# Spiking linear attention with a top-2 mixture-of-experts layer over slot tiles

A Trainium2 kernel in raw Bass, and a series of changes to it. Each change is traced through the code, then its result is given.

The kernel normalises and projects 32 token tiles into spikes, sums them with position tables, and adds the output spikes to `x`. Routing on DVE places each token's two choices in 71 slot tiles of 128 rows, and Pool scatters the rows to `slot_x`; the leftover slots hold pads. For each slot tile SP loads `ex`, PE runs the expert's matrices, ACT scales the result by `gate` into a ring of four `ey` buffers, and Pool adds it into `out` by an accumulating scatter. Counting semaphores order the engines, with `landed` giving each send the `y_out` counts to wait for. The routing and expert tables share one arena, so `place_in` offsets decide which tensors overlap.

## The inputs

The reference program's inputs, by name, type and shape:

~~~text
L0_attn_query: float32 [2, 2048, 256]
L0_attn_Wq: float32 [256, 256]
L0_attn_bq: float32 [256]
L0_attn_Wk: float32 [256, 256]
L0_attn_bk: float32 [256]
L0_attn_Wv: float32 [256, 256]
L0_attn_bv: float32 [256]
L0_attn_Wo: float32 [256, 256]
L0_attn_bo: float32 [256]
L0_attn_gq: float32 [256]
L0_attn_betaq: float32 [256]
L0_attn_gk: float32 [256]
L0_attn_betak: float32 [256]
L0_attn_gv: float32 [256]
L0_attn_betav: float32 [256]
L0_attn_go: float32 [256]
L0_attn_betao: float32 [256]
L0_attn_scale: float32 []
L0_ffn_router_w: float32 [8, 256]
L0_ffn_up_proj: float32 [8, 256, 512]
L0_ffn_down_proj: float32 [8, 256, 256]
~~~

## The kernel

This version passes the check below. Parts that the changes do not touch are left out, as marked.

~~~python
from contextlib import ExitStack
import numpy as np
import concourse.bass as bass
from concourse import mybir
F32 = mybir.dt.float32
F32R = mybir.dt.float32r
BF16 = mybir.dt.bfloat16
FP16 = mybir.dt.float16
I32 = mybir.dt.int32
ALU = mybir.AluOpType
ACT = mybir.ActivationFunctionType
AXX = mybir.AxisListType.X
P = 128
B, N, D = 2, 2048, 256
HEAD = 16
E, F = 8, 256
NT = B * N // P
NB = N // P
KC = D // P
G3, G4 = 3, 4
TOPK = 2
SLOT_TILES = (B * N * TOPK + E * (P - 1)) // P
QUADS = (SLOT_TILES - 1) // 4
SLOTS = SLOT_TILES * P
PADS = SLOTS - B * N * TOPK
PC = PADS // P
ROW = D + 4
X_CHUNKS = [(0, 4), (4, 8), (8, 16), (16, 24), (24, NT)]
RG = 4
EP = KC + 1
PIECES = E * EP
PW = 2 * F
EPS = 1e-5
BIG = 1.0e38
BELOW_ALL = -3.0e38
OFFSETS = [0, 1, -1, 2, -2, 4, -4, 8, -8]
WARM = 16
POOL_PIECES = 8
LGT_PIECE, BIAS_PIECE, RT_PIECE, XT_PIECE = 9, 13, 15, 17
XT_TILES = NT - RG
LEAD = 3
RING = 4
JUNK = 4
FREED, FREED_MORE = 14, 22
SCATTERED = 26
LATE_PIECES = {6 + 3 * k: POOL_PIECES + k for k in range(6)}
ATTENTION_PIECES = {1 + k: POOL_PIECES + 6 + k for k in range(PIECES - POOL_PIECES - 6)}
FIRST_ROWS = 14
def near_blocks(a):
    return [k for k in OFFSETS if 0 <= a + k < NB]
def spiking_moe(nc, x, w_all, w_first, router, bias, gain, beta, scale, experts, ident, ident_b, toep, far_map, far_pick,
                head_mask, before, route_const, pad_mark, out):
    with ExitStack() as ctx:
        def sem(name):
            return ctx.enter_context(nc.semaphore(name))
        slot_x = nc.dram_tensor("slot_x", (SLOTS, ROW), F32, kind="Internal").ap()
        vec_d = nc.dram_tensor("vec_d", (2, G4 * D), F32, kind="Internal").ap()
# ... lines 58 to 64 left out
        ctx.enter_context(nc.sbuf_tensor("arena", [P, room], F32))
        ends = {}
        def place_in(start):
            at = [start]
            def put(name, shape, dt=F32):
                t = nc.alloc_sbuf_tensor_at(name, shape, dt, offset=at[0])
                at[0] += int(np.prod(shape[1:])) * size[dt]
                at[0] += (-at[0]) % 64
                ends[start] = max(ends.get(start, 0), at[0])
                assert at[0] <= base + 4 * room, (name, at[0] - base - 4 * room)
                return t
            return put
        keep = place_in(base)
        thr_r = keep("thr_r", [P, G4 * D])
        bias_r = keep("bias_r", [P, D], F32R)
        wo_h = keep("wo_h", [P, KC, D], F32R)
        wo_l = keep("wo_l", [P, KC, D], F32R)
        scale_c = keep("scale_c", [P, 1])
        id_f = keep("id_f", [P, P])
        id_b = keep("id_b", [P, P], BF16)
        ones_r = keep("ones_r", [P, P], F32R)
        half_s = keep("half_s", [P, P], BF16)
        pick_s = keep("pick_s", [P, far_pick.shape[1]], BF16)
        mask_s = keep("mask_s", [P, P], BF16)
        neg_half = keep("neg_half", [P, NT])
        gate = keep("gate", [P, 4])
        half_gate = keep("half_gate", [P, 4])
        landed = keep("landed", [P, SLOT_TILES, 4], I32)
        pad_row = keep("pad_row", [P, ROW])
        last_row = keep("last_row", [P, 4])
        pos = keep("pos", [P, TOPK, NT], I32)
        owner_f = keep("owner_f", [P, SLOT_TILES])
        owner = keep("owner", [P, SLOT_TILES], I32)
        pad_i = keep("pad_i", [P, PC], I32)
        eps_c = keep("eps_c", [P, 1])
        ssq, veps, std, inv_std = (keep(n, [P, 2, 2 * G3]) for n in ("ssq", "veps", "std", "inv_std"))
        rstd = keep("rstd", [P, 2, B])
        junk = keep("junk", [P, JUNK, D], BF16)
        dest = keep("dest", [P, SLOT_TILES], I32)
        far_v = keep("far_v", [P, B * D], BF16)
        r_x = ends[base]
        xn = place_in(r_x)("xn", [P, NT, ROW])
        put = place_in(r_x)
        toep_s = put("toep_s", [P, len(OFFSETS), P], BF16)
# ... lines 109 to 111 left out
        kv = put("kv", [P, B * KC, P], FP16)
        x_more = r_x + FREED * ROW * 4
        assert (len(OFFSETS) + NB + 2 * KC * B + B * KC) * P * 2 + 2 * B * KC * P * 4 <= FREED * ROW * 4
        xo = place_in(x_more + (-x_more) % 64)("xo", [P, 4, B, D])
        assert x_more + 64 + 4 * B * D * 4 <= r_x + FREED_MORE * ROW * 4
# ... lines 117 to 144 left out
        put = place_in(r_q)
        lg2, work, first, second = (put(n, [P, NT, E]) for n in ("lg2", "work", "first", "second"))
        chosen = put("chosen", [P, NT, E], BF16)
        cnt, run_c = (put(n, [P, E, NT]) for n in ("cnt", "run_c"))
        slot_of = put("slot_of", [P, NT, E])
        best = put("best", [P, 4, NT])
        pos_f = put("pos_f", [P, TOPK, NT])
        per_e = put("per_e", [P, 8, E])
        per_i = put("per_i", [P, 2, E], I32)
        owner_w = put("owner_w", [P, SLOT_TILES, E])
        pad_w = put("pad_w", [P, PC, E])
        gwork = put("gwork", [P, 4, NT])
        pad_f = put("pad_f", [P, PC])
        rc = put("rc", [P, route_const.shape[1]])
        put = place_in(r_q + 4 * NT * E * 4 + NT * E * 2)
        first_f = put("first_f", [P, SLOT_TILES])
        landed_w = put("landed_w", [P, SLOT_TILES, 4], I32)
        assert (SLOT_TILES * 5 + 32) * 4 <= 3 * E * NT * 4
        r_a = max(ends[r_q], ends[r_v])
        put = place_in(r_a)
        w_h = put("w_h", [P, KC, G3 * D], F32R)
        w0_r = place_in(r_a + KC * G3 * D * 4)("w0_r", [P, G3 * D])
        w_l = put("w_l", [P, KC, G3 * D], F32R)
        r_e = r_a + 2 * KC * G3 * D * 4
        ew_f = put("ew_f", [P, 2, PW])
        ex = place_in(r_e)("ex", [P, 4, ROW])
        assert ends[r_e] >= ends[r_a]
        put = place_in(r_a)
        gact = put("gact", [P, 2, F])
        hid = put("hid", [P, 2, F])
        hidT_h = put("hidT_h", [P, 2, KC, P], F32R)
# ... lines 176 to 187 left out
        banks = [ctx.enter_context(nc.psum_tensor(f"bank{i}", [P, 512], F32)) for i in range(8)]
        def part(bank, h):
            return banks[bank][:, D * h:D * h + D]
# ... lines 191 to 203 left out
        o_ps = [part(6 + u, 0).bitcast(BF16) for u in range(2)]
        w_ps = [banks[4], banks[5]]
        def spk(a):
            return qT[:, a * B:(a + 1) * B, :]
        names = """vec_in bias_in const_in router_in ident_in scale_in w_in small_in toep_in
            base_in w_based row0_gone ones_in pool_set ones_set two_set two_out two_back w_summed b_summed w_signed w_halved w_parted wo_parted b_signed b_halved bias_set
            xstat_done xvar_done xrstd_done xn_done xs_ready x_turned xT_ready logitsT logitsT_set routed
            chosen_set ranked gap_set gate_exp gates_set placed pads_placed pads_marked pads_done scattered
            q_turned xh_set xl_set qT_set proj_done ssq_done std_done heron spk_done kv_done
            piece_h piece_l pool_piece far_built far_set half_summed kv_set
            ex_turned exh_set exl_set sends_begun up_done gact_done hid_done hid_turned hidh_set hidl_set down_done ey_done dest_done
            dve_order pool_order w_gone
            s_done o_done o_turned oT_set out_proj w_ssq w_var w_rstd w_spk spk_added scattered_first scattered_more gate_half gate_set landed_set""".split()
        names.append("eps_set")
        s = {n: sem(n) for n in names}
        x_in = [sem(f"x_in{c}") for c in range(len(X_CHUNKS))]
        piece_in = [sem(f"piece_in{i}") for i in range(2)]
        ex_in = [sem(f"ex_in{i}") for i in range(4)]
        y_out = [sem(f"y_out{i}") for i in range(4)]
        x_back = [sem(f"x_back{u}") for u in range(4)]
        out_done = [sem(f"out_done{u}") for u in range(4)]
        def num(i):
            return isinstance(i, int)
        def early(t, n):
            return num(t) and t < n
        def cut(ap2, start, width):
            return ap2[:, start:start + width] if num(start) else ap2[:, bass.ds(start, width)]
        def entry(t, i):
            if num(i):
                return t[:, i]
            ap = t[:, bass.ds(i, 1)]
            if len(ap.shape) == 3:
                return ap.rearrange("p a d -> p (a d)")
            return ap.rearrange("p a c d -> p (a c) d") if len(ap.shape) == 4 else ap.rearrange("p a c k d -> p (a c) k d")
        PAIR = [(0, 0), (0, 1), (0, 2), (1, 2), (1, 0), (1, 1)]
        def steps(body):
            for t in range(NT):
                body(t, t, None)
        def xT_part(t):
            if t < XT_TILES:
                return xT, t
            return (xT_v, t - XT_TILES) if t < XT_TILES + RG // 2 else (xT_q, t - XT_TILES - RG // 2)
        def xT_of(t):
            if num(t):
                where, at = xT_part(t)
                return flat2(where[:, at, :, :])
            return xT[:, bass.ds(t, 1), :, :].rearrange("p t c k -> p (t c k)")
        def piece(n, h):
            return ew[:, n, h, :] if num(n) else ew[:, bass.ds(n, 1), h, :].rearrange("p a w -> p (a w)")
        def loop(eng, n, unroll, body, peel):
            for t in range(peel):
                body(t, t)
            with eng.Fori(0, (n - peel) // unroll) as i:
                for u in range(unroll):
                    body(i * unroll + (peel + u), peel + u)
        def flat2(ap):
            return ap.rearrange("p c k -> p (c k)")
        block = ctx.enter_context(nc.Block())
        @block.sync
        def _(sp):
            for c, (lo, hi) in enumerate(X_CHUNKS):
                for b in range(B):
                    sp.dma_start(xn[:, lo + b:hi:B, 0:D], x_pairs[:, lo // B:hi // B, b, :]).then_inc(x_in[c], 16)
            sp.wait_ge(s["two_set"], 1)
            sp.dma_start(vec_d.rearrange("i (p j) -> p i j", p=P), two_col[:, :, :]).then_inc(s["two_out"], 16)
            sp.wait_ge(s["two_out"], 16)
            sp.dma_start(thr_r[:, :], vec_d[0].partition_broadcast(P)).then_inc(s["two_back"], 16)
            sp.dma_start(sgn_r[:, :], vec_d[1].partition_broadcast(P)).then_inc(s["two_back"], 16)
            def load_piece(n, u):
                if not early(n, 2):
                    sp.wait_ge(s["pool_piece"], n - 1)
                sp.dma_start(ew_f[:, u, :], entry(pieces, n)).then_inc(piece_in[u], 16)
            loop(sp, POOL_PIECES + 2, 2, lambda n, m: load_piece(n, m % 2), peel=4)
            def load_late(n):
                sp.wait_ge(s["piece_l"], n - 1 - POOL_PIECES)
                sp.dma_start(ew_f[:, n % 2, :], pieces[:, n]).then_inc(piece_in[n % 2], 16)
            for n in range(POOL_PIECES + 2, POOL_PIECES + len(LATE_PIECES)):
                load_late(n)
            sp.wait_ge(s["scattered_first"], 16 * TOPK * FREED)
            sp.dma_start(toep_s[:, :, :], toep).then_inc(s["toep_in"], 16)
            sp.dma_start(far_s[:, :], far_map).then_inc(s["toep_in"], 16)
            def load_tile(j, slot):
                if not early(j, 4):
                    sp.wait_ge(s["ex_turned"], j - 3)
                    sp.wait_ge(s["dest_done"], j - 3)
                    sp.wait_ge(s["gate_set"], j - 3)
                sp.dma_start(ex[:, slot, :], entry(slot_x_tiles, j)).then_inc(ex_in[slot], 16)
            def store_block(a):
                sp.wait_ge(s["spk_added"], a + 1)
                sp.dma_start(out_pairs[:, a], xo[:, a % 4, :, :]).then_inc(out_done[a % 4], 16)
            sp.wait_ge(s["scattered_more"], 16 * TOPK * (FREED_MORE - FREED))
            for a in range(NB):
                if a >= 4:
                    sp.wait_ge(out_done[a % 4], 16 * (a // 4))
                sp.dma_start(xo[:, a % 4, :, :], x_pairs[:, a, :, :]).then_inc(x_back[a % 4], 16)
                if a + 1 in ATTENTION_PIECES:
                    load_late(ATTENTION_PIECES[a + 1])
                if a >= 3:
                    store_block(a - 3)
                if a == FIRST_ROWS:
                    sp.wait_ge(s["scattered"], 16 * TOPK * (NT - FREED_MORE))
                    sp.wait_ge(s["pads_done"], 16 * PC)
                    sp.wait_ge(s["piece_l"], PIECES - POOL_PIECES)
                    for j in range(4):
                        load_tile(j, j)
# ... lines 309 to 317 left out
            for r in range(4):
                sp.wait_ge(y_out[r], 16 + 16 * len(range(r, SLOT_TILES, 4)))
        @block.scalar
        def _(act):
# ... lines 322 to 328 left out
            act.dma_start(second_row[:, :], ident[0:2, 1:3]).then_inc(s["bias_in"], 16)
            act.dma_start(rc[:, :], route_const).then_inc(s["const_in"], 16)
            act.dma_start(before_s[:, :], before).then_inc(s["const_in"], 16)
            act.dma_start(id_b[:, :], ident_b).then_inc(s["small_in"], 16)
# ... lines 333 to 335 left out
            def keep_xT(i):
                act.wait_ge(s["x_turned"], i + 1)
                where, at = xT_part(2 * i)
                nc.scalar.activation(where[:, at:at + 2, :, :].rearrange("p t c k -> p (t c k)"), x_ps[i % 4][:, :],
                                     ACT.Copy).then_inc(s["xT_ready"], 1)
            def keep_lgT(g):
                act.wait_ge(s["logitsT"], g + 1)
                nc.scalar.activation(lgT[:, g * RG * P:(g + 1) * RG * P], lgT_ps[g % 2][0:E, :], ACT.Copy).then_inc(s["logitsT_set"], 1)
            def sum_weights(n):
                c, g = n // G4, n % G4
                if n >= JUNK:
                    act.wait_ge(s["w_summed"], n - JUNK + 1)
                nc.scalar.activation(junk[:, n % JUNK, :], w_f[:, c, g * D:(g + 1) * D], ACT.Copy,
                                     accum_out=w_mean[:, 0, n:n + 1]).then_inc(s["w_summed"], 1)
            def sum_biases():
                act.wait_ge(s["w_summed"], KC * G4)
                nc.scalar.activation(junk[0:2, 0, :], bias_f[:, :], ACT.Copy, accum_out=b_mean[:, 0, 0:1]).then_inc(s["b_summed"], 1)
            def halve_weights(c):
                act.wait_ge(s["w_signed"], (c + 1) * G4)
                nc.scalar.activation(w_h[:, c, :], w_f[:, c, 0:G3 * D], ACT.Copy).then_inc(s["w_halved"], 1)
                nc.scalar.activation(wo_h[:, c, :], w_f[:, c, G3 * D:], ACT.Copy).then_inc(s["w_halved"], 1)
            def halve_biases():
                act.wait_ge(s["b_signed"], 1)
                nc.scalar.activation(bias_h[:, :], bias_f[:, :], ACT.Copy).then_inc(s["b_halved"], 1)
            def keep_xh(t):
                if t % RG == 0:
                    act.wait_ge(s["ones_in"], t // RG + 1)
                if t >= RING:
                    act.wait_ge(s["proj_done"], G3 * (t - RING + 1))
                nc.scalar.activation(flat2(xT_h[:, t % RING, :, :]), xT_of(t), ACT.Copy).then_inc(s["xh_set"], 1)
# ... lines 366 to 396 left out
            def keep_qT(t, m):
                act.wait_ge(s["q_turned"], t + 1)
                nc.scalar.activation(entry(qT, t), q_ps, ACT.Copy, bias=-1.0, scale=2.0).then_inc(s["qT_set"], 1)
            def squares(t, first):
                r = t // 2 % 2
                if first == JUNK:
                    act.wait_ge(s["ssq_done"], G3 * (t - 1) + 2)
                for i in (first, first + 1):
                    nc.scalar.activation(junk[:, i % JUNK, :], proj_ps[r][i], ACT.Square, accum_out=ssq[:, r, i:i + 1]).then_inc(s["ssq_done"], 1)
            def deviations(t):
                r = t // 2 % 2
                act.wait_ge(s["ssq_done"], G3 * (t + 1))
                nc.scalar.activation(std[:, r, :], ssq[:, r, :], ACT.Sqrt, scale=1.0 / D, bias=eps_c[:, 0:1]).then_inc(s["std_done"], 1)
# ... lines 410 to 440 left out
            def gate_act(j, m):
                act.wait_ge(s["up_done"], j + 1)
                if not early(j, 2):
                    act.wait_ge(s["hid_done"], j - 1)
                nc.scalar.activation(gact[:, m % 2, :], h_ps[m % 2][:, 0:F], ACT.Silu).then_inc(s["gact_done"], 1)
            def keep_exh(j, m):
                act.wait_ge(s["ex_turned"], j + 1)
                nc.scalar.activation(flat2(exT_h[:, m % 2, :, :]), ex_ps[m % 2], ACT.Copy).then_inc(s["exh_set"], 1)
            def keep_hidh(j, m):
                act.wait_ge(s["hid_turned"], j + 1)
                nc.scalar.activation(flat2(hidT_h[:, m % 2, :, :]), hT_ps[m % 2], ACT.Copy).then_inc(s["hidh_set"], 1)
            def keep_y(j, m, stored):
                act.wait_ge(s["down_done"], j + 1)
                act.wait_ge(s["gate_set"], j + 1)
                act.wait_ge(y_out[m % 4], 16 * (stored + 1) if num(stored) else stored * 16 + 16)
                nc.scalar.activation(ey[:, m % 4, :], y_ps[m % 2], ACT.Copy, scale=gate[:, m % 4:m % 4 + 1]).then_inc(s["ey_done"], 1)
            def expert(j, m, i):
                gate_act(j, m)
                if not (num(j) and j >= SLOT_TILES - 2):
                    keep_exh(j + 2, m + 2)
                if not early(j, 1):
                    keep_hidh(j - 1, m - 1)
                if not early(j, 2):
                    keep_y(j - 2, m - 2, i - 1 if m % 4 < 2 else i)
            def keep_oT(a):
                act.wait_ge(s["o_turned"], a + 1)
                if a >= 2:
                    act.wait_ge(s["out_proj"], B * (a - 1))
                nc.scalar.activation(oT[:, a % 2, :, :].rearrange("p c k -> p (c k)"), o_ps[a % 2], ACT.Copy).then_inc(s["oT_set"], 1)
            def out_squares(a):
                if a >= 2:
                    act.wait_ge(s["w_var"], a - 1)
                if a == 0:
                    act.wait_ge(s["ssq_done"], G3 * NT)
                else:
                    act.wait_ge(s["w_ssq"], B * a)
                act.wait_ge(s["out_proj"], B * (a + 1))
                for b in range(B):
                    nc.scalar.activation(junk[:, b, :], w_ps[a % 2][:, b * D:(b + 1) * D], ACT.Square,
                                         accum_out=ssq[:, a % 2, b:b + 1]).then_inc(s["w_ssq"], 1)
            for t in (NT - 4, NT - 3, NT - 2):
                keep_qT(t, t)
# ... lines 483 to 509 left out
        def _(pool):
            g = nc.gpsimd
            order = [0]
            def step(ins):
                order[0] += 1
                ins.then_inc(s["pool_order"], 1)
            def settled():
                pool.wait_ge(s["pool_order"], order[0])
            step(g.memset(neg_half[:, :], -0.5))
            g.memset(ones_b[:, :], 1.0).then_inc(s["ones_set"], 1)
            step(g.memset(pad_row[:, :], 0.0))
            step(g.memset(ones_r[:, :].bitcast(F32), 1.0))
            step(g.memset(far_v[:, :], 0.0))
            g.memset(eps_c[:, :], EPS).then_inc(s["eps_set"], 1)
            step(g.memset(half_s[:, :], 0.0))
            step(g.memset(bias_r[:, :].bitcast(F32), 0.0))
            settled()
            step(g.memset(half_s[0:NB, :], -0.5))
            settled()
            pool.dma_start(pad_row[:, D:ROW], pad_mark[:, 0:4]).then_inc(s["pads_marked"], 16)
            pool.dma_start(last_row[:, :], pad_mark[:, 4:8]).then_inc(s["pads_marked"], 16)
            def first_rstd(c):
                pool.wait_ge(s["xvar_done"], c + 1)
                cols = slice(*X_CHUNKS[c])
                g.tensor_tensor(xrstd[:, cols], xvar[:, cols], neg_half[:, cols], ALU.pow).then_inc(s["xrstd_done"], 1)
            def piece_lower(n, m):
                pool.wait_ge(s["piece_h"], n + 1)
                g.tensor_tensor(piece(n, 1), ew_f[:, m % 2, :], piece(n, 0).bitcast(F32), ALU.subtract).then_inc(s["pool_piece"], 1)
            def subtract_base(c):
                g.tensor_tensor(w_f[:, c, 0:G3 * D], w_f[:, c, 0:G3 * D], w0_r[:, :], ALU.subtract).then_inc(s["w_based"], 1)
            def set_ones(group):
                pool.wait_ge(s["logitsT"], group + 1)
                n = RG if (group + 1) * RG <= XT_TILES else RG // 2
                for t in range(0, RG, n):
                    where, at = xT_part(group * RG + t)
                    last = g.memset(where[0:1, at:at + n, 0, :], 1.0)
                last.then_inc(s["ones_in"], 1)
            first_rstd(0)
            first_rstd(1)
            pool.wait_ge(s["w_in"], 16)
            pool.wait_ge(s["base_in"], 16)
            subtract_base(1)
            pool.wait_ge(s["w_based"], 1)
            g.memset(w0_r[0:1, :], 0.0).then_inc(s["row0_gone"], 1)
            pool.wait_ge(s["row0_gone"], 1)
            subtract_base(0)
            for c in range(2, len(X_CHUNKS) - 1):
# ... lines 557 to 559 left out
            for n in range(1, POOL_PIECES):
                if n < 4:
                    set_ones(n - 1)
                if n == 4:
                    for group in range(3, NT // RG):
                        set_ones(group)
                    pool.wait_ge(s["w_halved"], 2 * KC)
                    g.tensor_tensor(wo_l[:, :, :], w_f[:, :, G3 * D:], wo_h[:, :, :].bitcast(F32), ALU.subtract).then_inc(s["wo_parted"], 1)
                piece_lower(n, n)
            def scatter(t):
                done = "scattered_first" if t < FREED else "scattered_more" if t < FREED_MORE else "scattered"
                for k in range(TOPK):
                    pool.indirect_dma_start(slot_x, bass.IndirectOffsetOnAxis(ap=pos[:, k, t:t + 1], axis=0),
                                            xn[:, t, :], None).then_inc(s[done], 16)
            def scatter_pad(c):
                pool.indirect_dma_start(slot_x, bass.IndirectOffsetOnAxis(ap=pad_i[:, c:c + 1], axis=0),
                                        pad_row[:, :], None).then_inc(s["pads_done"], 16)
            pool.wait_ge(s["placed"], 1)
            pool.wait_ge(s["gates_set"], 1)
            for t in range(SCATTERED):
                pool.wait_ge(s["proj_done"], G3 * (t + LEAD))
                scatter(t)
            def out_rstd(a):
                pool.wait_ge(s["w_var"], a + 1)
                if a >= 2:
                    pool.wait_ge(s["w_spk"], B * (a - 1))
                g.tensor_tensor(rstd[:, a % 2, 0:B], veps[:, a % 2, 0:B], neg_half[:, 0:B], ALU.pow).then_inc(s["w_rstd"], 1)
            for a in range(NB):
                out_rstd(a)
                if a < NT - SCATTERED:
                    scatter(SCATTERED + a)
                elif a == NT - SCATTERED:
                    pool.wait_ge(s["pads_placed"], 1)
                    pool.wait_ge(s["pads_marked"], 32)
                if 0 <= a - (NT - SCATTERED) < PC:
                    scatter_pad(a - (NT - SCATTERED))
            for u in range(4):
                pool.dma_start(out[B * N + u * P:B * N + (u + 1) * P, :], pad_row[:, 0:D]).then_inc(y_out[u], 16)
            pool.wait_ge(s["landed_set"], 1)
            def landings_before(j, n):
                _, counts = nc.values_load_multi_w_load_instructions(
                    landed[0:1, j:j + n, :].rearrange("p j r -> p (j r)"), engines=[mybir.EngineType.Pool],
                    min_val=16, max_val=16 * (SLOT_TILES // 4 + 2))
                return counts
            def send(j, counts):
                pool.wait_ge(s["dest_done"], j + 1)
                pool.wait_ge(s["ey_done"], j + 1)
                for r in range(4):
                    pool.wait_ge(y_out[r], counts[r])
                pool.indirect_dma_start(out, bass.IndirectOffsetOnAxis(ap=dest[:, j:j + 1], axis=0),
                                        ey[:, j % 4, :], None, compute_op=ALU.add).then_inc(y_out[j % 4], 16)
            for u in range(4):
                pool.wait_ge(out_done[u], 16 * NB // 4)
            for j in range(SLOT_TILES):
                if j % 4 == 0:
                    n = min(4, SLOT_TILES - j)
                    counts = landings_before(j, n)
                send(j, counts[j % 4 * 4:j % 4 * 4 + 4])
        @block.vector
        def _(dve):
            v = nc.vector
            order = [0]
            def step(ins):
                order[0] += 1
                return ins.then_inc(s["dve_order"], 1)
            def settled():
                dve.wait_ge(s["dve_order"], order[0])
# ... lines 627 to 669 left out
            def keep_xl(t):
                dve.wait_ge(s["xh_set"], t + 1)
                if t >= RING:
                    dve.wait_ge(s["proj_done"], G3 * (t - RING + 1))
                v.tensor_tensor(flat2(xT_l[:, t % RING, :, :]), xT_of(t), flat2(xT_h[:, t % RING, :, :]).bitcast(F32),
                                ALU.subtract).then_inc(s["xl_set"], 1)
# ... lines 676 to 707 left out
            def over_e(col):
                return col.unsqueeze(2).broadcast_to(all_te)
# ... lines 710 to 726 left out
            pick(lg2[:, :, :], best[:, 2, :], best[:, 3, :], second[:, :, :])
            v.tensor_tensor(chosen[:, :, :], first[:, :, :], second[:, :, :], ALU.add).then_inc(s["chosen_set"], 1)
            v.tensor_tensor(gwork[:, 0, :], best[:, 2, :], best[:, 0, :], ALU.subtract).then_inc(s["gap_set"], 1)
            keep_xl(2)
# ... lines 731 to 772 left out
            def rest_of_routing():
# ... lines 774 to 790 left out
                settled()
                v.tensor_copy(pad_i[:, :], pad_f[:, :]).then_inc(s["pads_placed"], 1)
            def landings():
                all_se = [P, SLOT_TILES, E]
# ... lines 795 to 804 left out
                v.tensor_scalar(landed[:, :, :], landed_w[:, :, :], 9, 4, ALU.logical_shift_right,
                                ALU.logical_shift_left).then_inc(s["landed_set"], 1)
            def keep_exl(j, m):
                dve.wait_ge(s["exh_set"], j + 1)
                v.tensor_tensor(flat2(exT_l[:, m % 2, :, :]), ex_ps[m % 2], flat2(exT_h[:, m % 2, :, :]).bitcast(F32),
                                ALU.subtract).then_inc(s["exl_set"], 1)
            heads = mask_s[:, :].unsqueeze(1).broadcast_to([P, B * KC, P])
            def piece_lower(n, m):
                dve.wait_ge(s["piece_h"], n + 1)
                v.tensor_tensor(piece(n, 1), ew_f[:, m % 2, :], piece(n, 0).bitcast(F32), ALU.subtract).then_inc(s["piece_l"], 1)
# ... lines 815 to 856 left out
            def hidden(j, m):
                dve.wait_ge(s["gact_done"], j + 1)
                v.tensor_tensor(hid[:, m % 2, :], gact[:, m % 2, :], h_ps[m % 2][:, F:2 * F], ALU.mult).then_inc(s["hid_done"], 1)
            def keep_hidl(j, m):
                dve.wait_ge(s["hidh_set"], j + 1)
                v.tensor_tensor(flat2(hidT_l[:, m % 2, :, :]), hT_ps[m % 2], flat2(hidT_h[:, m % 2, :, :]).bitcast(F32),
                                ALU.subtract).then_inc(s["hidl_set"], 1)
            def row_places(j, m, loaded):
                u = m % 4
                dve.wait_ge(ex_in[u], 16 * loaded)
                if not early(j, 4):
                    dve.wait_ge(s["ey_done"], j - 3)
                v.scalar_tensor_tensor(half_gate[:, u:u + 1], ex[:, u, D + 1:D + 2], cut(owner_f, j, 1), ex[:, u, D + 2:D + 3],
                                       ALU.is_equal, ALU.mult).then_inc(s["gate_half"], 1)
                v.tensor_scalar(cut(dest, j, 1), ex[:, u, D:D + 1], last_row[:, u:u + 1], None, ALU.min).then_inc(s["dest_done"], 1)
                dve.wait_ge(s["gate_half"], j + 1)
                v.tensor_tensor(gate[:, u:u + 1], half_gate[:, u:u + 1], ex[:, u, D + 3:ROW], ALU.add).then_inc(s["gate_set"], 1)
            def expert(j, m, i):
                hidden(j, m)
                if not (num(j) and j >= SLOT_TILES - 2):
                    keep_exl(j + 2, m + 2)
                row_places(j, m, i + 1)
                if not early(j, 1):
                    keep_hidl(j - 1, m - 1)
            def out_spike(a):
                dve.wait_ge(s["s_done"], a + 1)
                if a >= 2:
                    dve.wait_ge(s["o_turned"], a - 1)
                v.tensor_scalar(o_spk[:, a % 2, :], s_ps[a % 2][:, :], scale_c[:, 0:1], 0.5, ALU.mult, ALU.is_ge).then_inc(s["o_done"], 1)
            def out_variance(a):
                dve.wait_ge(s["w_ssq"], B * (a + 1))
                v.tensor_scalar(veps[:, a % 2, 0:B], ssq[:, a % 2, 0:B], 1.0 / D, EPS, ALU.mult, ALU.add).then_inc(s["w_var"], 1)
            def spike_out(a):
                dve.wait_ge(s["w_rstd"], a + 1)
                for b in range(B):
                    v.scalar_tensor_tensor(spk(a)[:, b, :], w_ps[a % 2][:, b * D:(b + 1) * D], rstd[:, a % 2, b:b + 1],
                                           thr_r[:, G3 * D:], ALU.mult, ALU.is_ge).then_inc(s["w_spk"], 1)
            def add_x(a):
                dve.wait_ge(x_back[a % 4], 16 * (a // 4 + 1))
                dve.wait_ge(s["w_spk"], B * (a + 1))
                both = xo[:, a % 4, :, :]
                v.tensor_tensor(both, both, spk(a), ALU.add).then_inc(s["spk_added"], 1)
            deviations(NT // 2 - 1)
            spikes(NT // 2 - 1, 0, 6)
            dve.wait_ge(s["half_summed"], 1)
            dve.wait_ge(s["scattered_first"], 16 * TOPK * FREED)
            v.tensor_tensor(kv[:, :, :], kv_ps[:, :].rearrange("p (g k) -> p g k", k=P), heads, ALU.mult).then_inc(s["kv_set"], 1)
            dve.wait_ge(s["scale_in"], 16)
# ... lines 905 to 936 left out
        def _(pe):
            mm = nc.tensor.matmul
            turn = nc.tensor.transpose
            def three(dst, a_h, a_l, b_h, b_l, first, last):
                mm(dst, a_h, b_h, start=first, stop=False)
                mm(dst, a_h, b_l, start=False, stop=False)
                return mm(dst, a_l, b_h, start=False, stop=last)
# ... lines 944 to 980 left out
            def ranks():
                pe.wait_ge(s["const_in"], 32)
                pe.wait_ge(s["ones_set"], 1)
                pe.wait_ge(s["chosen_set"], 1)
                picks = chosen[:, :, :].rearrange("p t e -> p (t e)")
                mm(rank_ps[:, 0:NT * E], before_s[:, :], picks, start=True, stop=True)
                mm(rank_ps[:, NT * E:], ones_b[:, :], picks, start=True, stop=True).then_inc(s["ranked"], 1)
            def turn_q(t, m):
                pe.wait_ge(s["spk_done"], G3 * (t + 1))
                if not early(t, 1):
                    pe.wait_ge(s["qT_set"], t)
                for c in range(KC):
                    last = turn(q_ps[:, c * P:(c + 1) * P], qk_spk[:, m % 4, 0, c * P:(c + 1) * P], id_b[:, :])
                last.then_inc(s["q_turned"], 1)
# ... lines 995 to 1006 left out
            def sum_kv(t, m):
                for c in range(KC):
                    g = (m % B) * KC + c
                    last = mm(kv_ps[:, g * P:(g + 1) * P], qk_spk[:, m % 4, 1, c * P:(c + 1) * P], cut(v_spk, t * D + c * P, P),
                              start=False, stop=False, skip_group_check=True)
                last.then_inc(s["kv_done"], 1)
            def open_kv():
                pe.wait_ge(s["placed"], 1)
                for c in range(B * KC):
                    mm(kv_ps[:, c * P:(c + 1) * P], far_v[:, 0:P], id_b[:, :], start=(c == 0), stop=False, skip_group_check=True)
# ... lines 1017 to 1031 left out
            def experts_of(j, n):
                _, es = nc.values_load_multi_w_load_instructions(
                    cut(owner[0:1, :], j, n), engines=[mybir.EngineType.PE], min_val=0, max_val=E - 1,
                    skip_runtime_bounds_check_because="a count of at most E - 1 experts' ends")
                return [ew[:, bass.ds(e * EP, EP), :, :] for e in es]
            def turn_ex(j, m, loaded):
                u = m % 4
                pe.wait_ge(ex_in[u], 16 * loaded)
                for c in range(KC):
                    last = turn(ex_ps[m % 2][:, c * P:(c + 1) * P], ex[:, u, c * P:(c + 1) * P], id_f[:, :])
                last.then_inc(s["ex_turned"], 1)
            def up_proj(j, m, w):
                u = m % 2
                pe.wait_ge(s["exl_set"], j + 1)
                for c in range(KC):
                    last = three(h_ps[u][:, :], exT_h[:, u, c, :], exT_l[:, u, c, :], w[:, c, 0, :], w[:, c, 1, :], c == 0, c == KC - 1)
                last.then_inc(s["up_done"], 1)
            def turn_hid(j, m):
                u = m % 2
                if num(j) and j < 2:
                    pe.wait_ge(s["w_spk"], B * (NB - 1 + j))
                pe.wait_ge(s["hid_done"], j + 1)
                for c in range(KC):
# ... lines 1055 to 1063 left out
            def expert(j, m, i, w, w_down):
                up_proj(j, m, w)
                if not (num(j) and j >= SLOT_TILES - 2):
                    turn_ex(j + 2, m + 2, i + 1 + (m % 4 >= 2))
                if not early(j, 2):
                    down_proj(j - 2, m - 2, w_down)
                if not early(j, 1):
                    turn_hid(j - 1, m - 1)
            def sum_far(lo, hi):
                for a in range(lo, hi):
                    lead = NB - 1 - a
                    last = mm(far_ps[:, :], pick_s[:, lead:lead + P], v_spk[:, a * B * D:(a + 1) * B * D], start=(a == 0), stop=(a == NB - 1))
                if hi == NB:
                    last.then_inc(s["far_built"], 1)
            def near_sum(a):
                if a >= 2:
                    pe.wait_ge(s["o_done"], a - 1)
                for n, k in enumerate(near_blocks(a)):
                    mm(s_ps[a % 2][:, :], toep_s[:, OFFSETS.index(k), :], v_spk[:, (a + k) * B * D:(a + k + 1) * B * D],
                       start=(n == 0), stop=False, skip_group_check=True)
            def rest_of_sum(a):
# ... lines 1085 to 1088 left out
                for b in range(B):
                    for c in range(KC):
                        g = b * KC + c
                        last = mm(dst[:, g * P:(g + 1) * P], qT[:, a * B + b, c * P:(c + 1) * P], kv[:, g, :],
                                  start=False, stop=(g == B * KC - 1), skip_group_check=True)
                last.then_inc(s["s_done"], 1)
            def turn_o(a):
                pe.wait_ge(s["o_done"], a + 1)
                if a == 0:
                    pe.wait_ge(s["qT_set"], NT)
                if a >= 2:
                    pe.wait_ge(s["oT_set"], a - 1)
                for g in range(B * KC):
                    last = turn(o_ps[a % 2][:, g * P:(g + 1) * P], o_spk[:, a % 2, g * P:(g + 1) * P], id_b[:, :])
                last.then_inc(s["o_turned"], 1)
            def project_out(a):
                pe.wait_ge(s["oT_set"], a + 1)
                if a >= 2:
                    pe.wait_ge(s["w_spk"], B * (a - 1))
                for b in range(B):
                    dst = w_ps[a % 2][:, b * D:(b + 1) * D]
                    mm(dst, ones_r[:, :], bias_r[:, :], start=True, stop=False)
                    for c in range(KC):
                        mm(dst, oT[:, a % 2, b * KC + c, :], wo_h[:, c, :], start=False, stop=False)
                        last = mm(dst, oT[:, a % 2, b * KC + c, :], wo_l[:, c, :], start=False, stop=(c == KC - 1))
                    last.then_inc(s["out_proj"], 1)
            pe.wait_ge(s["pads_placed"], 1)
            w4 = experts_of(0, 4)
# ... lines 1117 to 1163 left out
def position_tables():
# ... lines 1165 to 1178 left out
    for a in range(NB):
        near = [a + k for k in near_blocks(a)]
        for m in range(NB):
            if m not in near:
                level = np.median(blocks[a, m])
                far_map[m, a, :] = level
                for l, j in zip(*np.nonzero(blocks[a, m] - level)):
                    far_map[NB * (edges.index(int(j)) + 1) + m, a, l] += blocks[a, m, l, j] - level
    return toep, far_map.reshape(P, NB * P), far_pick
def kernel(**inputs):
# ... lines 1189 to 1191 left out
    def w(name):
        return np.asarray(inputs["L0_" + name])
    bf16 = ml_dtypes.bfloat16
    toep, far_map, far_pick = position_tables()
    no = np.arange(P)
    tile_no = np.arange(NT)
    first_token = (tile_no % B) * N + tile_no // B * P
    route_const = np.concatenate([
        np.broadcast_to(E - np.arange(E), (P, E)),
        np.broadcast_to(np.arange(E * NT) % NT > 0, (P, E * NT)),
        np.broadcast_to(np.arange(SLOT_TILES) * P, (P, SLOT_TILES)),
        np.arange(PC)[None, :] * P + no[:, None],
        first_token[None, :] + no[:, None],
    ], axis=1).astype(np.float32)
    pad_mark = np.stack([np.full(P, TOPK * B * N), np.full(P, -1), np.zeros(P), np.zeros(P), *(B * N + u * P + no for u in range(4))], axis=1)
    up = w("ffn_up_proj").reshape(E, KC, P, PW)
    down = w("ffn_down_proj").reshape(E, KC, P, D).transpose(0, 2, 1, 3).reshape(E, 1, P, KC * D)
    w_all = np.concatenate([w("attn_W" + n).T for n in "qkvo"], axis=1)
    w_first = w_all[0, 0:G3 * D].copy()
    w_all[0, 0:G3 * D] = np.concatenate([w("attn_b" + n) for n in "qkv"])
    arrays = {
        "x": w("attn_query"),
        "w_all": w_all,
        "w_first": w_first,
        "router": w("ffn_router_w").T,
        "bias": np.broadcast_to(w("attn_bo"), (2, D)),
        "gain": np.concatenate([w("attn_g" + n) for n in "qkvo"]),
        "beta": np.concatenate([w("attn_beta" + n) for n in "qkvo"]),
        "scale": w("attn_scale").reshape(1),
        "experts": np.concatenate([up, down], axis=1).reshape(PIECES, P, PW),
        "ident": np.eye(P, dtype=np.float32),
        "ident_b": np.eye(P).astype(bf16),
        "toep": toep.astype(bf16),
        "far_map": far_map.astype(bf16),
        "far_pick": far_pick.astype(bf16),
        "head_mask": (no[:, None] // HEAD == no[None, :] // HEAD).astype(bf16),
        "before": (no[:, None] < no[None, :]).astype(bf16),
        "route_const": route_const,
        "pad_mark": pad_mark.astype(np.float32),
    }
    arrays = {n: np.ascontiguousarray(a) for n, a in arrays.items()}
    nc = bacc.Bacc("TRN2", target_bir_lowering=False, num_devices=1)
    args = [nc.dram_tensor(n, a.shape, mybir.dt.from_np(a.dtype), kind="ExternalInput").ap() for n, a in arrays.items()]
    args.append(nc.dram_tensor("out", (B * N + 4 * P, D), F32, kind="ExternalOutput").ap())
    spiking_moe(nc, *args)
    return run(nc, [arrays], core_ids=[0]).results[0]["out"][0:B * N].reshape(B, N, D)
~~~

## The check

Each version is built for the chip and then run in the instruction-level simulator with its race detector on. The run must end, and the outputs must be finite and agree with the reference within bounds. A version can fail by a data race (a PSUM bank conflict among them), a semaphore race, a deadlock, NaN or inf, wrong values, a read of memory that it has not written, or a refusal by the build. The simulator fills memory that was never written with NaN and refuses most reads of bytes that still belong to an earlier tile.

## Change 1, to the kernel above

~~~diff
--- before.py
+++ after.py
@@ -91,7 +91,6 @@
         half_gate = keep("half_gate", [P, 4])
         landed = keep("landed", [P, SLOT_TILES, 4], I32)
         pad_row = keep("pad_row", [P, ROW])
-        last_row = keep("last_row", [P, 4])
         pos = keep("pos", [P, TOPK, NT], I32)
         owner_f = keep("owner_f", [P, SLOT_TILES])
         owner = keep("owner", [P, SLOT_TILES], I32)
@@ -154,12 +153,12 @@
         owner_w = put("owner_w", [P, SLOT_TILES, E])
         pad_w = put("pad_w", [P, PC, E])
         gwork = put("gwork", [P, 4, NT])
-        pad_f = put("pad_f", [P, PC])
-        rc = put("rc", [P, route_const.shape[1]])
         put = place_in(r_q + 4 * NT * E * 4 + NT * E * 2)
         first_f = put("first_f", [P, SLOT_TILES])
         landed_w = put("landed_w", [P, SLOT_TILES, 4], I32)
         assert (SLOT_TILES * 5 + 32) * 4 <= 3 * E * NT * 4
+        pad_f = put("pad_f", [P, PC])
+        rc = put("rc", [P, route_const.shape[1]])
         r_a = max(ends[r_q], ends[r_v])
         put = place_in(r_a)
         w_h = put("w_h", [P, KC, G3 * D], F32R)
@@ -213,7 +212,7 @@
             piece_h piece_l pool_piece far_built far_set half_summed kv_set
             ex_turned exh_set exl_set sends_begun up_done gact_done hid_done hid_turned hidh_set hidl_set down_done ey_done dest_done
             dve_order pool_order w_gone
-            s_done o_done o_turned oT_set out_proj w_ssq w_var w_rstd w_spk spk_added scattered_first scattered_more gate_half gate_set landed_set""".split()
+            s_done o_done o_turned oT_set out_proj w_ssq w_var w_rstd w_spk spk_added scattered_first scattered_more gate_half gate_set landed_set marks_set""".split()
         names.append("eps_set")
         s = {n: sem(n) for n in names}
         x_in = [sem(f"x_in{c}") for c in range(len(X_CHUNKS))]
@@ -279,6 +278,9 @@
                 sp.dma_start(ew_f[:, n % 2, :], pieces[:, n]).then_inc(piece_in[n % 2], 16)
             for n in range(POOL_PIECES + 2, POOL_PIECES + len(LATE_PIECES)):
                 load_late(n)
+            sp.wait_ge(s["marks_set"], 1)
+            for u in range(4):
+                sp.dma_start(out[B * N + u * P // 4:B * N + (u + 1) * P // 4, :], pad_row[0:P // 4, 0:D]).then_inc(y_out[u], 16)
             sp.wait_ge(s["scattered_first"], 16 * TOPK * FREED)
             sp.dma_start(toep_s[:, :, :], toep).then_inc(s["toep_in"], 16)
             sp.dma_start(far_s[:, :], far_map).then_inc(s["toep_in"], 16)
@@ -526,8 +528,8 @@
             settled()
             step(g.memset(half_s[0:NB, :], -0.5))
             settled()
-            pool.dma_start(pad_row[:, D:ROW], pad_mark[:, 0:4]).then_inc(s["pads_marked"], 16)
-            pool.dma_start(last_row[:, :], pad_mark[:, 4:8]).then_inc(s["pads_marked"], 16)
+            pool.sem_inc(s["marks_set"], 1)
+            pool.dma_start(pad_row[:, D:ROW], pad_mark).then_inc(s["pads_marked"], 16)
             def first_rstd(c):
                 pool.wait_ge(s["xvar_done"], c + 1)
                 cols = slice(*X_CHUNKS[c])
@@ -590,16 +592,15 @@
                     scatter(SCATTERED + a)
                 elif a == NT - SCATTERED:
                     pool.wait_ge(s["pads_placed"], 1)
-                    pool.wait_ge(s["pads_marked"], 32)
+                    pool.wait_ge(s["pads_marked"], 16)
                 if 0 <= a - (NT - SCATTERED) < PC:
                     scatter_pad(a - (NT - SCATTERED))
-            for u in range(4):
-                pool.dma_start(out[B * N + u * P:B * N + (u + 1) * P, :], pad_row[:, 0:D]).then_inc(y_out[u], 16)
             pool.wait_ge(s["landed_set"], 1)
             def landings_before(j, n):
                 _, counts = nc.values_load_multi_w_load_instructions(
                     landed[0:1, j:j + n, :].rearrange("p j r -> p (j r)"), engines=[mybir.EngineType.Pool],
-                    min_val=16, max_val=16 * (SLOT_TILES // 4 + 2))
+                    min_val=16, max_val=16 * (SLOT_TILES // 4 + 2),
+                    skip_runtime_bounds_check_because="a count of at most all tiles of one remainder and the first round")
                 return counts
             def send(j, counts):
                 pool.wait_ge(s["dest_done"], j + 1)
@@ -868,7 +869,7 @@
                     dve.wait_ge(s["ey_done"], j - 3)
                 v.scalar_tensor_tensor(half_gate[:, u:u + 1], ex[:, u, D + 1:D + 2], cut(owner_f, j, 1), ex[:, u, D + 2:D + 3],
                                        ALU.is_equal, ALU.mult).then_inc(s["gate_half"], 1)
-                v.tensor_scalar(cut(dest, j, 1), ex[:, u, D:D + 1], last_row[:, u:u + 1], None, ALU.min).then_inc(s["dest_done"], 1)
+                v.tensor_scalar(cut(dest, j, 1), ex[:, u, D:D + 1], 0.0, None, ALU.add).then_inc(s["dest_done"], 1)
                 dve.wait_ge(s["gate_half"], j + 1)
                 v.tensor_tensor(gate[:, u:u + 1], half_gate[:, u:u + 1], ex[:, u, D + 3:ROW], ALU.add).then_inc(s["gate_set"], 1)
             def expert(j, m, i):
@@ -1203,7 +1204,7 @@
         np.arange(PC)[None, :] * P + no[:, None],
         first_token[None, :] + no[:, None],
     ], axis=1).astype(np.float32)
-    pad_mark = np.stack([np.full(P, TOPK * B * N), np.full(P, -1), np.zeros(P), np.zeros(P), *(B * N + u * P + no for u in range(4))], axis=1)
+    pad_mark = np.stack([B * N + no, np.full(P, -1), np.zeros(P), np.zeros(P)], axis=1)
     up = w("ffn_up_proj").reshape(E, KC, P, PW)
     down = w("ffn_down_proj").reshape(E, KC, P, D).transpose(0, 2, 1, 3).reshape(E, 1, P, KC * D)
     w_all = np.concatenate([w("attn_W" + n).T for n in "qkvo"], axis=1)
@@ -1232,6 +1233,6 @@
     arrays = {n: np.ascontiguousarray(a) for n, a in arrays.items()}
     nc = bacc.Bacc("TRN2", target_bir_lowering=False, num_devices=1)
     args = [nc.dram_tensor(n, a.shape, mybir.dt.from_np(a.dtype), kind="ExternalInput").ap() for n, a in arrays.items()]
-    args.append(nc.dram_tensor("out", (B * N + 4 * P, D), F32, kind="ExternalOutput").ap())
+    args.append(nc.dram_tensor("out", (B * N + P, D), F32, kind="ExternalOutput").ap())
     spiking_moe(nc, *args)
     return run(nc, [arrays], core_ids=[0]).results[0]["out"][0:B * N].reshape(B, N, D)
~~~

The change gives all pads one shared set of `P` rows at the end of `out`, drops `last_row`, has SP zero those rows after `marks_set`, and places `pad_f` and `rc` after `landed_w`. Two things are to be checked: whether `rc` and `pad_f` share no bytes with `run_c` or `slot_of` while both are live, and whether `landed` orders any two sends that add to one pad row.

`route_const` has 8 + 256 + 71 + 7 + 32 = 374 columns, so `rc` takes 1496 bytes per partition. Counted from `r_q`, `run_c` holds bytes 5632 to 6656 and `slot_of` 6656 to 7680. The second `put` starts at 4608: `first_f` ends at 4892, `landed_w` runs from 4928 to 6064, `pad_f` starts at 6080 and `rc` covers 6144 to 7640.

ACT's DMA fills `rc`, and `ranks()` waits for `const_in` 32 before the choices are counted, so `run_c` is written over loaded constants. Columns 8 to 263 are a mask with one entry for each of `run_c`'s 8 × 32, so both are live together. `run_c` takes columns 0 to 127. A read of `rc` then meets bytes of `run_c` and is refused; a chip would read counts as constants.

`pad_mark` names row `B * N + no` for all seven pad columns, while `landed` comes from one `first_f` per tile and separates experts, not tiles of one expert. That is a second fault, met later, because sends wait for `landed_set`, behind the routing.

Verdict: it reads memory that it has not written, or goes out of bounds.

Result: the version read memory that it had not written, or went out of bounds.

~~~text
RuntimeError: Attempt to read data for sbuf tensor rc_127 (id: 85) accessed memory that's potentially conflicting with
  - run_c_115 (line 70, 
~~~

## Change 2, to the kernel above

~~~diff
--- before.py
+++ after.py
@@ -594,7 +594,7 @@
                 if 0 <= a - (NT - SCATTERED) < PC:
                     scatter_pad(a - (NT - SCATTERED))
             for u in range(4):
-                pool.dma_start(out[B * N + u * P:B * N + (u + 1) * P, :], pad_row[:, 0:D]).then_inc(y_out[u], 16)
+                pool.dma_start(out[B * N + u * P // 4:B * N + (u + 1) * P // 4, :], pad_row[0:P // 4, 0:D]).then_inc(y_out[u], 16)
             pool.wait_ge(s["landed_set"], 1)
             def landings_before(j, n):
                 _, counts = nc.values_load_multi_w_load_instructions(
~~~

The change makes the four zeroing stores on the Pool queue write `P // 4` rows each, from `pad_row[0:P // 4, 0:D]`, where each wrote `P` rows. Two things are to be checked: whether every row from `B * N` on that `dest` can name is written before a send accumulates into it, and whether the `y_out` waits in `send` order each accumulate after the zeroing stores to its rows.

A pad carries `TOPK * B * N` = 8192, and `row_places` takes the minimum with `last_row[:, u:u + 1]`, so its `dest` is 4096 + 128u + p, up to row 4607. The stores now cover 4 × 32 rows, 4096 to 4223. An accumulate into rows 4224 to 4607 reads the simulator's NaN fill. The sum returns to the same row, and `kernel` returns `[0:B * N]`, rows 0 to 4095. Token rows are complete, since Pool waits for all 64 on each `out_done[u]` before the first send.

Rows 4096 to 4223 are written by all four stores and named by sends with u = 0. `send` waits on every `y_out[r]` for `counts[r]`, which `min_val=16` bounds from below. Before the first send each `y_out[r]` has one store's 16 coming, so 16 means that this store has landed in full. The source `pad_row[0:P // 4, 0:D]` was zeroed before `settled()`, and each store still adds 16, so the later waits on `y_out` keep their counts.

Verdict: it passes the check.

Result: the version passed the check.

## Change 3, to the kernel above

~~~diff
--- before.py
+++ after.py
@@ -590,7 +590,7 @@
                     scatter(SCATTERED + a)
                 elif a == NT - SCATTERED:
                     pool.wait_ge(s["pads_placed"], 1)
-                    pool.wait_ge(s["pads_marked"], 32)
+                    pool.wait_ge(s["pads_marked"], 16)
                 if 0 <= a - (NT - SCATTERED) < PC:
                     scatter_pad(a - (NT - SCATTERED))
             for u in range(4):
~~~

The change lowers the Pool queue's wait on `pads_marked` ahead of the pad scatters from 32 to 16, while two DMAs still add 16 each to it. Two things are to be checked: whether the columns `pad_row[:, D:ROW]` have landed in full before `scatter_pad` reads them, and whether `last_row` has landed, by an order that semaphores carry, before `row_places` reads it.

Pool issues two mark DMAs after the memsets, into `pad_row[:, D:ROW]` and `last_row`, each adding 16 to `pads_marked`. A count of 16 may mix parts of both. The Trainium skill's page "DMA: Bandwidth & Descriptors" adds, however, that a SWDGE transfer posts +1 from all 16 engines, each landing only after every earlier write from that engine. The 28 scatters with `t < FREED` follow on the same queue, and DVE waits for their full 16 × 2 × 14 = 448 on `scattered_first` before it sets `kv`. `out_variance` is called below that wait, and Pool passes `out_rstd(6)`, which waits on `w_var`, before the first `scatter_pad`. The marks have therefore landed in full, whatever `pads_marked` shows.

`last_row` is read by `row_places`, on the DVE queue behind the same wait for 448, and its DMA precedes those 28 scatters too. Its `ex_in` wait adds a second path: SP loads a tile only after `pads_done` reaches 16 × 7 = 112, the full count of seven scatters issued after both mark DMAs.

Verdict: it passes the check.

Result: the version passed the check.
